# A change to a kernel

A Trainium2 kernel in raw Bass. Each change is traced through the code before it is run; then its result is given, and at the end why.

## The inputs

From the reference program:

~~~python
kernel_name = 'mk_seq_postln_d1_jaxref_r8_2b4ec6'
~~~

The reference program's inputs, by name, type and shape:

~~~text
L0_attn_hidden_states: float32 [8, 1024, 128]
L0_attn_q_w: float32 [1024, 128]
L0_attn_k_w: float32 [256, 128]
L0_attn_v_w: float32 [256, 128]
L0_attn_o_w: float32 [128, 1024]
L0_attn_dw_r: float32 [128, 1, 7]
L0_attn_pw_r: float32 [128, 128]
L0_attn_dw_i: float32 [128, 1, 7]
L0_attn_pw_i: float32 [128, 128]
L0_attn_gate_w: float32 [128, 128]
L0_attn_alpha_raw: float32 [1]
L0_ffn_centroid: float32 [8, 128]
L0_ffn_Wg: float32 [8, 128, 342]
L0_ffn_bg: float32 [8, 342]
L0_ffn_W1: float32 [8, 128, 342]
L0_ffn_b1: float32 [8, 342]
L0_ffn_W2: float32 [8, 342, 128]
L0_ffn_b2: float32 [8, 128]
~~~

## The kernel

This version passes the check below. Parts that the changes do not touch are left out, as marked.

~~~python
from contextlib import ExitStack
import numpy as np
import concourse.bass as bass
from concourse import mybir
P = 128
B, SEQ, D = 8, 1024, 128
C = 64
NC = SEQ // C
FR, FI = C // 2 + 1, C // 2
LOW = 4
HR, HI = FR - LOW, FI - LOW
KS = 7
NH, NKV, HD = 16, 4, 64
NHP = NH // 2
TB = SEQ // P
NT = B * TB
LT = NC * LOW
E, HF, TOPK = 8, 342, 2
HG = HF // 3
NPAIR = E * (E - 1) // 2
EPS = 1e-5
ROW = 144
RD = D + E
UNITS = TOPK * NT + NPAIR - 1
ITER = (UNITS + 1) // 2
SETTLE = ITER - NT
UPAD = 2 * ITER
WE = 4 * HF + 6 * D
W2 = 4 * HF
GATS = 4
# ... lines 31 to 33 left out
U32 = mybir.dt.uint32
I32 = mybir.dt.int32
ALU = mybir.AluOpType
ACT = mybir.ActivationFunctionType
AX = mybir.AxisListType.X
BIG = 3.0e38
MAGIC = 0x5F3759DF
def pair_order():
    out = []
    for a in range(E - 1):
        rest = list(range(a + 1, E))
        out += [(a, b) for b in (rest if a % 2 == 0 else rest[::-1])]
    return out
# ... lines 47 to 76 left out
def resident_constants():
# ... lines 78 to 85 left out
    parts["rev"] = np.tile(E - np.arange(E), (P, 1))
    parts["iota"] = np.tile(np.arange(P), (P, 1))
    parts["unit"] = np.tile(np.arange(UPAD), (P, 1))
    parts["part"] = np.arange(P)[:, None]
    parts["tstart"] = np.arange(P)[:, None] * P
    parts["tend"] = np.arange(P)[:, None] * P + P
    parts["ev"] = np.tile(np.arange(E), (P, 1))
    return parts
def packed(parts):
    cols, at = {}, 0
    for k, v in parts.items():
        cols[k] = (at, at + v.shape[1])
        at += v.shape[1]
    return np.concatenate(list(parts.values()), axis=1).astype(np.float32), cols
def program(nc, x, qw, kw, vw, ow, dwr, pwr, dwi, pwi, gw, alpha, cent, Wg, bg, W1, b1, W2, b2, cst1, cst2, out):
    c1, c2 = packed(constants())[1], packed(resident_constants())[1]
    n1, n2 = cst1.shape[1], cst2.shape[1]
    rows_dram = nc.dram_tensor("rows_dram", (NT * P, RD), F32).ap()
# ... lines 104 to 106 left out
    with ctx:
        def sb(name, shape, dt=F32):
            return ctx.enter_context(nc.sbuf_tensor(name, shape, dt))
        ps = ctx.enter_context(nc.psum_tensor("ps", [P, 8, 512], F32))
# ... lines 111 to 118 left out
        idx = sb("idx", [P, NT], U32)
        steptab = sb("steptab", [1, ITER, 8], I32)
        phase1(nc, locals())
        phase2(nc, locals())
def phase1(nc, g):
# ... lines 124 to 126 left out
    with ctx:
        def sb(name, shape, dt=F32):
            return ctx.enter_context(nc.sbuf_tensor(name, shape, dt))
        def sem(name):
            return ctx.enter_context(nc.semaphore(name))
# ... lines 132 to 150 left out
        XF = sb("XF", [P, NC, C])
        XR, XI = XF[:, :, 0:FR], XF[:, :, FR:C]
        XL = sb("XL", [P, 2, 2, LT])
        YR = sb("YR", [P, NC, HR])
        YI = sb("YI", [P, NC, HI])
        G = sb("G", [P, 2, TB, C])
        QB = sb("QB", [P, 2, NHP, 2, LT])
        kT = sb("kT", [P, NKV, 2, LT])
        VB = sb("VB", [P, 2, NKV, 2, HD])
        xln = sb("xln", [P, 2, LT])
        gate = sb("gate", [P, NC])
        gtan = sb("gtan", [P, NC])
        Sb = sb("Sb", [P, 2, NHP, LT])
        Pb = sb("Pb", [P, 2, NHP, LT])
        mx = sb("mx", [P, 2, NHP])
        sm = sb("sm", [P, 2, NHP])
        rs = sb("rs", [P, 2, NHP])
        PT = sb("PT", [P, 2, NKV, P])
        OT = sb("OT", [P, NKV, 2, 2, LT])
        VT = sb("VT", [P, TB, 2, C])
        Vs = sb("Vs", [P, TB, D])
        x1T = sb("x1T", [P, TB, P])
        bn = sb("bn", [P, TB, 6])
        mv = sb("mv", [P, TB, 2])
        vh = sb("vh", [P, TB])
        y0 = sb("y0", [P, TB])
        ya = sb("ya", [P, TB])
        yb = sb("yb", [P, TB])
        c15 = sb("c15", [P, TB])
        c0 = sb("c0", [P, TB])
        nmr = sb("nmr", [P, TB])
        c128 = sb("c128", [P, TB])
        st = sb("st", [P, 2 * HF + 3 * D])
        stl = sb("stl", [P, 2 * HF])
        st2 = st[0:HG + 1, 2 * HF:2 * HF + 3 * D].rearrange("p (k d) -> p k d", k=3)
        raw = VT[:, :, :, :].rearrange("p a i b -> p (a i b)")
        raw2 = Vs[:, :, :].rearrange("p a b -> p (a b)")
        raw3 = x1T[:, :, :].rearrange("p a b -> p (a b)")
        s = {k: sem("p1_" + k) for k in (
            "const_in", "ct_zero", "top_two", "raw_in", "raw3_in", "x_in", "xres_in", "w_in", "rows_out", "prep_mm", "prep_cp", "prep_cst", "prep_al", "dw_in",
            "dft_done", "proj_done", "s_done", "pt_done", "ot_done", "a_done", "vt_done", "pw_done",
            "z_done", "t_done", "r_done", "mean_done",
            "xr_ev", "q_ev", "k_ev", "v_ev", "gelu_done", "pt_ev", "ot_ev", "exp_done", "vs_ev", "gate_done", "tan_done",
            "x1t_ev", "whi_done", "wsub_done", "xln_ev", "st_zero",
            "xl_done", "conv", "conv_done", "max_done", "sub_done", "sum_done", "rec_done", "al_done", "vg_done", "zs_done",
            "bn_done", "bn_seen", "mv_done", "seed_done", "x1_done", "lg_ev", "sq_done", "wlo_done",
            "pn_done", "c15_done", "newton", "rstd_done")}
        preps = []
        qr = raw.rearrange("p (j d) -> p j d", j=8)
        owr = raw2.rearrange("p (k h a e) -> p k h a e", k=NKV, a=2, h=2)
        kvr = raw3.rearrange("p (j d) -> p j d", j=8)
        for j in range(8):
            preps.append((qr[:, j, :], P))
        for j in range(8):
            preps.append((raw2[:, j * P:(j + 1) * P], P))
        for j in range(8):
            preps.append((kvr[0:E if j == 7 else P, j, :], E if j == 7 else P))
        def steps(eng, step):
            step(0, True, False, False)
            step(1, True, True, False)
            step(2, True, True, True)
            with eng.Fori(3, B) as s_:
                step(s_, True, True, True)
            step(B, False, True, True)
            step(B + 1, False, False, True)
        block = ctx.enter_context(nc.Block())
        @block.sync
        def _(sp):
            sp.dma_start(qr, g["qw"].rearrange("(j p) d -> p j d", p=P)).then_inc(s["raw_in"], 16)
            for h in range(2):
                for a in range(2):
                    sp.dma_start(owr[:, :, h, a, :], g["ow"].rearrange("o (k a h e) -> a h o k e", k=NKV, a=2, h=2)[a, h])\
                      .then_inc(s["raw_in"], 16)
            sp.dma_start(kvr[:, 0:2, :], g["kw"].rearrange("(j p) d -> p j d", p=P)).then_inc(s["raw3_in"], 16)
            sp.dma_start(kvr[:, 2:4, :], g["vw"].rearrange("(j p) d -> p j d", p=P)).then_inc(s["raw3_in"], 16)
            sp.dma_start(kvr[:, 4, :], g["pwr"]).then_inc(s["raw3_in"], 16)
            sp.dma_start(kvr[:, 5, :], g["pwi"]).then_inc(s["raw3_in"], 16)
            sp.dma_start(kvr[:, 6, :], g["gw"]).then_inc(s["raw3_in"], 16)
            sp.dma_start(kvr[0:E, 7, :], g["cent"]).then_inc(s["raw3_in"], 16)
            def step(t, X, Y, T):
                if X:
                    sp.wait_ge(s["dft_done"], 2 * t)
                    sp.dma_start(xt[:, :, :], x_t[bass.ds(t, 1), :, :, :].rearrange("b p j d -> p (b j) d")).then_inc(s["x_in"], 16)
                    if Y:
                        sp.wait_ge(s["whi_done"], 2 * t)
                        sp.wait_ge(s["wlo_done"], 2 * t)
                    else:
                        sp.wait_ge(s["st_zero"], 1)
                    e = bass.ds(t, 1)
                    sp.dma_start(st[:, 0:HF], g["Wg"][e, :, :].rearrange("a d h -> d (a h)")).then_inc(s["w_in"], 16)
                    sp.dma_start(st[:, HF:2 * HF], g["W1"][e, :, :].rearrange("a d h -> d (a h)")).then_inc(s["w_in"], 16)
                    sp.dma_start(st2[0:HG, :, :], g["W2"][e, :, :].rearrange("a (k p) d -> p (a k) d", p=HG)).then_inc(s["w_in"], 16)
                    sp.dma_start(st2[HG:HG + 1, 0, :], g["b2"][e, :]).then_inc(s["w_in"], 16)
                    for w, a in enumerate((g["Wg"], g["W1"])):
                        last = a[e, D - 1:D, :].rearrange("a d h -> (a d) h").broadcast_to((P, HF))
                        sp.dma_start(stl[:, w * HF:(w + 1) * HF], last).then_inc(s["w_in"], 16)
                if T:
                    sp.wait_ge(s["x1_done"], TB * (t - 1))
                    sp.dma_start(rows_t[bass.ds(t - 2, 1), :, :, 0:D].rearrange("b p j d -> p (b j) d"), x1s[:, :, :]).then_inc(s["rows_out"], 16)
                if Y:
                    if T:
                        sp.wait_ge(s["x1_done"], TB * (t - 1))
                    sp.dma_start(xres[:, :, :], x_t[bass.ds(t - 1, 1), :, :, :].rearrange("b p j d -> p (b j) d")).then_inc(s["xres_in"], 16)
            steps(sp, step)
            sp.wait_ge(s["rows_out"], 16 * B)
# ... lines 256 to 268 left out
                def turned(h):
                    pe.wait_ge(s["x1t_ev"], 2 * (t - 2) + h)
                    for j in range(4):
                        mm = pe.transpose(ps[:, 7, j * P:(j + 1) * P], x1s[:, 4 * h + j, :], ident)
                    mm.then_inc(s["t_done"], 1)
# ... lines 274 to 374 left out
        def _(act):
# ... lines 376 to 400 left out
            def step(t, X, Y, T):
                def turned(h):
                    act.wait_ge(s["t_done"], 2 * (t - 2) + h + 1)
                    act.wait_ge(s["r_done"], t - 2)
                    nc.scalar.activation(x1T[:, 4 * h:4 * h + 4, :].rearrange("p j m -> p (j m)"), ps[:, 7, :], ACT.Copy).then_inc(s["x1t_ev"], 1)
                def gelu(b, i, first):
                    y, n = ((YR, HR), (YI, HI))[i]
                    act.wait_ge(s["conv_done"], 2 * b + i + 1)
                    if not first:
                        act.wait_ge(s["pw_done"], 2 * b)
                    nc.scalar.activation(G[:, i, :, 0:2 * n], y[:, :, :].rearrange("p (j c) f -> p j (c f)", c=2), ACT.Gelu).then_inc(s["gelu_done"], 1)
# ... lines 412 to 450 left out
                if T:
# ... lines 452 to 454 left out
                    for j in range(TB):
                        nc.scalar.activation(x1s[:, j, :], xres[:, j, :], ACT.Identity, bias=nmr[:, j:j + 1], scale=y0[:, j:j + 1]).then_inc(s["x1_done"], 1)
                if X:
                    act.wait_ge(s["wsub_done"], t + 1)
# ... lines 459 to 462 left out
                def softmax(i):
                    act.wait_ge(s["sub_done"], 2 * t + i + 1)
                    nc.scalar.activation(Sb[:, i, :, :], Sb[:, i, :, :], ACT.Exp, scale=1.0 / 8).then_inc(s["exp_done"], 1)
# ... lines 466 to 496 left out
        def _(dve):
# ... lines 498 to 513 left out
            def conv(t, i, first, taps):
                y, x, n, off = ((YR, XR, HR, LOW), (YI, XI, HI, LOW - 1))[i]
                for k in taps:
                    m = n - k
                    src = x[:, :, off:off + m]
                    w = dw[:, i, KS - 1 - k:KS - k]
                    if k == 0:
                        if not first:
                            dve.wait_ge(s["gelu_done"], 2 * t - 1 + i)
                        v.tensor_scalar(y[:, :, :], src, w, None, ALU.mult).then_inc(s["conv"], 1)
                    else:
                        dve.wait_ge(s["conv"], 14 * t + 7 * i + k)
                        ins = v.scalar_tensor_tensor(out=y[:, :, k:n], in0=src, scalar=w, in1=y[:, :, k:n], op0=ALU.mult, op1=ALU.add)
                        ins.then_inc(s["conv"], 1)
                if KS - 1 in taps:
                    dve.wait_ge(s["conv"], 14 * t + 7 * i + 7)
                    dve.sem_inc(s["conv_done"], 1)
            def logits(t):
                dve.wait_ge(s["r_done"], t - 1)
                v.tensor_copy(lg[:, bass.ds((t - 2) * TB, TB), :], ps[:, 7, :].rearrange("p (j c) -> p j c", j=TB)[:, :, 0:E]).then_inc(s["lg_ev"], 1)
            def finish(t, first, T):
                dve.wait_ge(s["bn_done"], TB * t)
                if not first:
                    dve.wait_ge(s["sq_done"], t - 1)
                dve.sem_inc(s["bn_seen"], 1)
                for j in range(TB):
                    v.bn_aggr(mv[:, j, :], bn[:, j, :]).then_inc(s["mv_done"], 1)
                dve.wait_ge(s["mv_done"], TB * t)
                v.tensor_scalar(vh[:, :], mv[:, :, 1], EPS, None, ALU.add).then_inc(s["seed_done"], 1)
                dve.wait_ge(s["seed_done"], 4 * (t - 1) + 1)
                v.tensor_scalar(ya[:, :].bitcast(I32), vh[:, :].bitcast(I32), 1, None, ALU.arith_shift_right).then_inc(s["seed_done"], 1)
                dve.wait_ge(s["seed_done"], 4 * (t - 1) + 2)
                v.tensor_scalar(y0[:, :].bitcast(I32), ya[:, :].bitcast(I32), -1, MAGIC, ALU.mult, ALU.add).then_inc(s["seed_done"], 1)
                v.tensor_scalar(vh[:, :], vh[:, :], 0.5, None, ALU.mult).then_inc(s["seed_done"], 1)
                if T:
                    logits(t)
            def step(t, X, Y, T):
                if X:
                    if Y:
                        dve.wait_ge(s["proj_done"], 4 * t)
                        dve.wait_ge(s["mean_done"], t)
                        dve.wait_ge(s["xln_ev"], t)
                    dve.wait_ge(s["xr_ev"], 2 * (t + 1))
                    for d in range(2):
                        for i in range(2):
                            ins = v.tensor_copy(XL[:, i, d, :].rearrange("p (c f) -> p c f", f=LOW)[:, :, i:LOW],
                                                (XR, XI)[i][:, :, 0:LOW - i]).then_inc(s["xl_done"], 1)
                if T:
                    early = isinstance(t, int) and t == 2
                    finish(t - 1, early, not early)
                if X:
                    conv(t, 0, not Y, range(KS))
                if Y:
                    dve.wait_ge(s["gate_done"], t)
                    if T:
                        dve.wait_ge(s["vt_done"], 2 * (t - 1))
                    for h in range(2):
                        dve.wait_ge(s["pw_done"], 2 * (t - 1) + h + 1)
                        for i, n in enumerate((HR, HI)):
                            ins = v.tensor_tensor(VT[:, 4 * h:4 * h + 4, i, 0:2 * n].rearrange("p j (c f) -> p j c f", c=2),
                                                  ps[:, h, i * 4 * C:(i + 1) * 4 * C].rearrange("p (j m) -> p j m", j=4)[:, :, 0:2 * n].rearrange("p j (c f) -> p j c f", c=2),
                                                  gate[:, 8 * h:8 * h + 8].rearrange("p (j c) -> p j c", c=2).unsqueeze(3).broadcast_to((P, 4, 2, n)), ALU.mult)
                        ins.then_inc(s["vg_done"], 1)
                if X:
                    conv(t, 1, not Y, range(0, 2))
                if Y:
                    dve.wait_ge(s["a_done"], t)
                    dve.wait_ge(s["xln_ev"], t)
                    for i, (first, n) in enumerate(((2 * HI, LOW), (2 * HR, LOW - 1))):
                        ins = v.scalar_tensor_tensor(out=VT[:, :, 1 - i, first:C].rearrange("p j (c f) -> p j c f", c=2),
                                                     in0=ps[:, 6, i * LT:(i + 1) * LT].rearrange("p (j c f) -> p j c f", c=2, f=LOW)[:, :, :, LOW - n:LOW],
                                                     scalar=al[:, 0:1],
                                                     in1=xln[:, i, :].rearrange("p (j c f) -> p j c f", c=2, f=LOW)[:, :, :, LOW - n:LOW],
                                                     op0=ALU.mult, op1=ALU.subtract)
                    ins.then_inc(s["al_done"], 1)
                def scores(i):
                    dve.wait_ge(s["s_done"], 2 * t + i + 1)
                    sc = ps[:, 4 + i, :].rearrange("p (n k) -> p n k", n=NHP)
                    v.tensor_reduce(mx[:, i, :], sc, AX, ALU.max).then_inc(s["max_done"], 1)
                    dve.wait_ge(s["max_done"], 2 * t + i + 1)
                    if Y:
                        dve.wait_ge(s["pn_done"], 2 * t)
                    v.tensor_tensor(Sb[:, i, :, :], sc, mx[:, i, :].unsqueeze(2).broadcast_to((P, NHP, LT)), ALU.subtract).then_inc(s["sub_done"], 1)
                if X:
                    scores(0)
# ... lines 599 to 601 left out
                if X:
                    for i in range(2):
                        dve.wait_ge(s["exp_done"], 2 * t + i + 1)
                        v.tensor_reduce(sm[:, i, :], Sb[:, i, :, :], AX, ALU.add).then_inc(s["sum_done"], 1)
                        dve.wait_ge(s["sum_done"], 2 * t + i + 1)
                        v.reciprocal(rs[:, i, :], sm[:, i, :]).then_inc(s["rec_done"], 1)
                        if i == 0:
                            conv(t, 1, not Y, range(4, 5))
                if Y:
                    dve.wait_ge(s["xres_in"], 16 * t)
                    if T:
                        dve.wait_ge(s["x1_done"], TB * (t - 1))
                    for h in range(2):
                        dve.wait_ge(s["z_done"], 2 * (t - 1) + h + 1)
                        xr = xres[:, 4 * h:4 * h + 4, :].rearrange("p j d -> p (j d)")
                        v.scalar_tensor_tensor(out=xr, in0=xr, scalar=2.0, in1=ps[:, 2 + h, :], op0=ALU.mult, op1=ALU.add).then_inc(s["zs_done"], 1)
                if X:
                    conv(t, 1, not Y, range(5, KS))
                if Y:
                    for j in range(TB):
                        if j % 4 == 0:
                            dve.wait_ge(s["zs_done"], 2 * (t - 1) + j // 4 + 1)
                        v.bn_stats(bn[:, j, :], xres[:, j, :]).then_inc(s["bn_done"], 1)
                if T and not Y:
                    dve.wait_ge(s["lg_ev"], B - 1)
                    dve.wait_ge(s["sq_done"], B - 1)
                    links = [0]
                    def link(ins):
                        links[0] += 1
                        ins.then_inc(s["top_two"], 1)
                        dve.wait_ge(s["top_two"], links[0])
                    top_two(nc, g, 0, (B - 1) * TB, link)
                    logits(t)
            steps(dve, step)
        @block.gpsimd
        def _(pool):
            v = nc.gpsimd
            v.memset(c0[:, :], 0.0)
            v.memset(c128[:, :], float(D))
            v.memset(c15[:, :], 1.5).then_inc(s["c15_done"], 1)
            pool.wait_ge(s["c15_done"], 1)
            def step(t, X, Y, T):
                if X:
                    pool.wait_ge(s["w_in"], 96 * (t + 1))
                    v.tensor_tensor(st[:, 0:2 * HF], st[:, 0:2 * HF], stl[:, :], ALU.subtract).then_inc(s["wsub_done"], 1)
                    pool.wait_ge(s["whi_done"], 2 * (t + 1))
                    e = bass.ds(t, 1)
                    v.tensor_tensor(wts[:, e, 2 * HF:4 * HF].rearrange("p a h -> p (a h)"), st[:, 0:2 * HF],
                                    wts[:, e, 0:2 * HF].rearrange("p a h -> p (a h)").bitcast(F32), ALU.subtract).then_inc(s["wlo_done"], 1)
                    w2 = wts[0:HG + 1, e, W2:WE].rearrange("p a (k w d) -> p (a k) w d", k=3, w=2)
                    v.tensor_tensor(w2[:, :, 1, :], st2[:, :, :], w2[:, :, 0, :].bitcast(F32), ALU.subtract).then_inc(s["wlo_done"], 1)
                    for i in range(2):
                        pool.wait_ge(s["rec_done"], 2 * t + i + 1)
                        if Y:
                            pool.wait_ge(s["pt_done"], 2 * t)
                        v.tensor_tensor(Pb[:, i, :, :], Sb[:, i, :, :], rs[:, i, :].unsqueeze(2).broadcast_to((P, NHP, LT)), ALU.mult).then_inc(s["pn_done"], 1)
                if Y:
                    pool.wait_ge(s["seed_done"], 4 * t)
                    for n in range(3):
                        v.tensor_tensor(ya[:, :], y0[:, :], y0[:, :], ALU.mult).then_inc(s["newton"], 1)
                        pool.wait_ge(s["newton"], 15 * (t - 1) + 4 * n + 1)
                        v.tensor_tensor(yb[:, :], ya[:, :], vh[:, :], ALU.mult).then_inc(s["newton"], 1)
                        pool.wait_ge(s["newton"], 15 * (t - 1) + 4 * n + 2)
                        v.tensor_tensor(yb[:, :], c15[:, :], yb[:, :], ALU.subtract).then_inc(s["newton"], 1)
                        pool.wait_ge(s["newton"], 15 * (t - 1) + 4 * n + 3)
                        ins = v.tensor_tensor(y0[:, :], y0[:, :], yb[:, :], ALU.mult).then_inc(s["newton"], 1)
                        pool.wait_ge(s["newton"], 15 * (t - 1) + 4 * n + 4)
                    v.tensor_tensor(ya[:, :], mv[:, :, 0], y0[:, :], ALU.mult).then_inc(s["newton"], 1)
                    pool.wait_ge(s["newton"], 15 * (t - 1) + 13)
                    v.tensor_tensor(nmr[:, :], c0[:, :], ya[:, :], ALU.subtract).then_inc(s["rstd_done"], 1)
                    pool.wait_ge(s["rstd_done"], t)
                    v.tensor_tensor(ya[:, :], y0[:, :], y0[:, :], ALU.mult).then_inc(s["newton"], 1)
                    v.tensor_tensor(yb[:, :], mv[:, :, 1], c128[:, :], ALU.mult).then_inc(s["newton"], 1)
                    pool.wait_ge(s["newton"], 15 * t)
                    v.tensor_tensor(sq[:, bass.ds((t - 1) * TB, TB)], ya[:, :], yb[:, :], ALU.mult).then_inc(s["sq_done"], 1)
            steps(pool, step)
def phase2(nc, g):
    with ExitStack() as ctx:
        xs = ctx.enter_context(nc.sbuf_tensor("xs", [P, NT, ROW], F32))
        def sem(name):
            return ctx.enter_context(nc.semaphore(name))
        gat = tuple(sem("gat%d" % i) for i in range(GATS))
        placed = sem("placed")
        block = ctx.enter_context(nc.Block())
        g = dict(g, xs=xs, gat=gat, placed=placed, sem=sem, block=block)
        route(nc, g)
        experts(nc, g)
def top_two(nc, g, lo, hi, link):
    v = nc.vector
    lg, sq, cn, dist, eq, oh1, oh2, m1, m2, km = (g[k] for k in ("lg", "sq", "cn", "dist", "eq", "oh1", "oh2", "m1", "m2", "km"))
    rev = g["cr"][:, g["c2"]["rev"][0]:g["c2"]["rev"][1]]
    def part(a):
        return a[:, lo:hi, :]
    def over_e(a):
        return a[:, lo:hi].unsqueeze(2).broadcast_to((P, hi - lo, E))
    def over_t(a):
        return a.unsqueeze(1).broadcast_to((P, hi - lo, E))
    link(v.tensor_tensor(part(dist), part(lg), over_t(cn[:, :]), ALU.add))
    link(v.tensor_tensor(part(dist), part(dist), over_e(sq), ALU.add))
    link(v.tensor_scalar(part(dist), part(dist), 1e-12, None, ALU.max))
    for m, oh in ((m1, oh1), (m2, oh2)):
        link(v.tensor_reduce(m[:, lo:hi], part(dist), AX, ALU.max))
# ... lines 704 to 707 left out
        if m is m1:
            link(v.scalar_tensor_tensor(out=part(dist), in0=part(oh), scalar=-BIG, in1=part(dist), op0=ALU.mult, op1=ALU.add))
def route(nc, g):
    ps, cr, ident, c2, lg, sq, cn, rows_t, idx, steptab, wts, xs, gat, placed, block = (
        g[k] for k in ("ps", "cr", "ident", "c2", "lg", "sq", "cn", "rows_t", "idx", "steptab", "wts", "xs", "gat", "placed", "block"))
    order = pair_order()
    NP = len(order)
    QUARTER = NP * NT // 4
    assert NP * NT == 4 * QUARTER and QUARTER <= 512
    with ExitStack() as ctx:
        def sb(name, shape, dt=F32):
            return ctx.enter_context(nc.sbuf_tensor(name, shape, dt))
        def sem(name):
            return g["sem"]("rt_" + name)
        def con(name, rows=P):
            return cr[0:rows, c2[name][0]:c2[name][1]]
# ... lines 724 to 727 left out
        OH = sb("OH", [P, NP * NT], BF16)
# ... lines 729 to 735 left out
        pos = sb("pos", [P, NT])
        posi = sb("posi", [P, NT], I32)
        hii = sb("hii", [P, NT], I32)
        hif = sb("hif", [P, NT])
        TQ = 4
        NQ = NT // TQ
# ... lines 742 to 761 left out
        parts = nc.dram_tensor("bias_parts", (2, E, 2 * HF), F32R).ap()
# ... lines 763 to 771 left out
        def _(dve):
            v = nc.vector
            n = [0]
            def link(ins):
                n[0] += 1
                ins.then_inc(s_d, 1)
                dve.wait_ge(s_d, n[0])
            def over_e(a):
                return a.unsqueeze(2).broadcast_to((P, NT, E))
            def over_t(a):
                return a.unsqueeze(1).broadcast_to((P, NT, E))
            v.tensor_copy(trimb[:, :], con("trim"))
            top_two(nc, g, (B - 1) * TB, NT, link)
            v.sem_inc(s_w, 1)
            link(v.tensor_tensor(maskT[:, :, :].rearrange("p e t -> p t e"), oh1[:, :, :], oh2[:, :, :], ALU.add))
            at = 0
            for a in range(E - 1):
                w = E - 1 - a
                if a % 2 == 0:
                    ins = v.tensor_tensor(OH[:, at * NT:(at + w) * NT].rearrange("p (b t) -> p b t", b=w),
                                          maskT[:, a:a + 1, :].broadcast_to((P, w, NT)), maskT[:, a + 1:E, :], ALU.mult)
                else:
                    for k in range(w):
                        ins = v.tensor_tensor(OH[:, (at + k) * NT:(at + k + 1) * NT], maskT[:, a, :], maskT[:, E - 1 - k, :], ALU.mult)
                at += w
            ins.then_inc(s_oh, 1)
            dve.wait_ge(s_sq, 2)
            v.tensor_tensor(df[:, :], s2[:, :], s1[:, :], ALU.subtract).then_inc(s_df, 1)
            dve.wait_ge(s_one, 1)
            dve.wait_ge(s_mm, 2)
            for c in range(4):
                link(v.tensor_tensor_scan(csum[:, c * QUARTER:(c + 1) * QUARTER], onesf[:, :], ps[:, 4 + c, 0:QUARTER],
                                          0.0 if c == 0 else csum[:, c * QUARTER - 1:c * QUARTER], ALU.mult, ALU.add))
            v.memset(Sn[:, 0:1], 0.0)
            cv = csum[0:NT, :].rearrange("p (a t) -> p a t", t=NT)
            v.tensor_copy(Sn[:, 1:NP], cv[:, 0:NP - 1, NT - 1])
            link(v.tensor_copy(En[:, :], cv[:, :, NT - 1]))
            link(v.tensor_scalar(pr[:, :], Sn[:, :], con("tend", NT), None, ALU.is_lt))
            link(v.scalar_tensor_tensor(out=pr[:, :], in0=En[:, :], scalar=con("tstart", NT), in1=pr[:, :], op0=ALU.is_gt, op1=ALU.mult))
            link(v.tensor_tensor(pb[:, :], En[:, :], Sn[:, :], ALU.is_gt))
            v.tensor_tensor(pr[:, :], pr[:, :], pb[:, :], ALU.mult).then_inc(s_pr, 1)
            for c in range(4):
                ins = v.tensor_tensor(posm[:, c * QUARTER:(c + 1) * QUARTER], csum[:, c * QUARTER:(c + 1) * QUARTER], ps[:, c, 0:QUARTER], ALU.add)
            link(ins)
            link(v.tensor_tensor(posm[:, :], posm[:, :], OH[:, :], ALU.mult))
            link(v.tensor_reduce(pos[:, :], posm[:, :].rearrange("p (a t) -> p t a", t=NT), AX, ALU.add))
            link(v.tensor_copy(posi[:, :], pos[:, :]))
            link(v.tensor_scalar(hii[:, :], posi[:, :], 7, None, ALU.arith_shift_right))
            link(v.tensor_copy(hif[:, :], hii[:, :]))
            v.tensor_copy(hib[:, :], hif[:, :])
            link(v.scalar_tensor_tensor(out=lob[:, :], in0=hif[:, :], scalar=-float(P), in1=pos[:, :], op0=ALU.mult, op1=ALU.add))
            dve.wait_ge(s_ex, 1)
            link(v.tensor_scalar(dn[:, :], ew[:, :], 1.0, None, ALU.add))
            link(v.reciprocal(w1[:, :], dn[:, :]))
            link(v.tensor_tensor(w2[:, :], w1[:, :], ew[:, :], ALU.mult))
            link(v.tensor_tensor(we[:, :, :], oh1[:, :, :], over_e(w1[:, :]), ALU.mult))
            link(v.tensor_tensor(eq[:, :, :], oh2[:, :, :], over_e(w2[:, :]), ALU.mult))
            v.tensor_tensor(we[:, :, :], we[:, :, :], eq[:, :, :], ALU.add).then_inc(s_we, 1)
            dve.wait_ge(s_prc, 1)
            link(v.tensor_copy(prT[:, :], ps[0:NP, 4, 0:NT]))
            v.sem_inc(s_nd, 1)
            dve.wait_ge(s_prc, 2)
            link(v.tensor_scalar(need[:, :], ps[0:NT, 5, 0:E], 0.0, None, ALU.is_gt))
            v.sem_inc(s_nd, 1)
            dve.wait_ge(s_prc, 3)
            link(v.tensor_reduce(ubase[:, :], ps[0:NT, 6, 0:E], AX, ALU.add))
            link(v.tensor_tensor_scan(uinc[:, :], onese[:, :], need[:, :], ubase[:, 0:1], ALU.mult, ALU.add))
            link(v.tensor_tensor(upos[:, :], uinc[:, :], need[:, :], ALU.mult))
            link(v.tensor_scalar(upos[:, :], upos[:, :], -1.0, None, ALU.add))
            for e in range(E):
                v.tensor_scalar(uhot[:, e, :], con("unit", NT), upos[:, e:e + 1], None, ALU.is_equal)
            v.tensor_copy(ulhs[:, :, 0], con("part", NT).broadcast_to((NT, E)))
            v.tensor_copy(ulhs[:, :, 1], con("ev", NT))
            v.tensor_scalar(ulhs[:, :, 2], con("ev", NT), -float(E), None, ALU.add).then_inc(s_u, 1)
            dve.wait_ge(s_io, 2)
            for c in range(4):
                part = slice(c * NQ // 4, (c + 1) * NQ // 4)
                def over_m(a, m):
                    return a.rearrange("p (c j) -> p c j", j=TQ)[:, part, :].unsqueeze(2).broadcast_to((P, NQ // 4, m, TQ))
                def over_c(m):
                    return io4[:, 0:m, :].unsqueeze(1).broadcast_to((P, NQ // 4, m, TQ))
# ... lines 853 to 858 left out
            def fields(f):
                return steptab[:, :, f:f + 2]
            def unit(a):
                return a.rearrange("p (i u) -> p i u", u=2)
# ... lines 863 to 871 left out
            dve.wait_ge(s_wd, 16 * B)
            v.scalar_tensor_tensor(out=idx[:, :], in0=inv[:, NT:], scalar=float(P), in1=inv[:, 0:NT], op0=ALU.mult, op1=ALU.add).then_inc(placed, 1)
        @block.scalar
        def _(act):
            act.wait_ge(s_w, 1)
            nc.scalar.activation(s1[:, :], m1[:, :], ACT.Sqrt).then_inc(s_sq, 1)
            nc.scalar.activation(s2[:, :], m2[:, :], ACT.Sqrt).then_inc(s_sq, 1)
            act.wait_ge(s_df, 1)
            nc.scalar.activation(ew[:, :], df[:, :], ACT.Exp).then_inc(s_ex, 1)
            for c in range(4):
                part = slice(c * NQ // 4, (c + 1) * NQ // 4)
                act.wait_ge(s_hi, c + 1)
                nc.scalar.activation(hihot[:, part, 0, :, :], hieq[:, part, :, :], ACT.Copy, scale=con("part")).then_inc(s_hip, 1)
        @block.gpsimd
        def _(pool):
            v = nc.gpsimd
            v.memset(onesf[:, :], 1.0)
            v.memset(onesb[:, :], 1.0)
            v.memset(onese[:, :], 1.0)
            v.memset(zb[:, :], 0.0).then_inc(s_one, 1)
            pool.wait_ge(s_oh, 1)
            v.tensor_copy(iob[:, :], con("iota")[:, 0:NT]).then_inc(s_io, 1)
            v.tensor_copy(io4[:, :, :], con("iota").unsqueeze(2).broadcast_to((P, P, TQ))).then_inc(s_io, 1)
            pool.wait_ge(s_bin, 32)
            v.tensor_copy(bhi[:, :], braw[:, :]).then_inc(s_bsplit, 1)
            pool.wait_ge(s_bsplit, 1)
            v.tensor_tensor(blo[:, :], braw[:, :], bhi[:, :].bitcast(F32), ALU.subtract).then_inc(s_bsplit, 1)
            for k, part in enumerate((bhi, blo)):
                pool.wait_ge(s_bsplit, k + 1)
                pool.dma_start(parts[k], part[:, :]).then_inc(s_bout, 16)
            pool.wait_ge(s_bout, 32)
            for k in range(2):
                pool.dma_start(wts[D - 1:D, :, 2 * k * HF:2 * (k + 1) * HF], parts[k:k + 1]).then_inc(s_bout, 16)
            v.memset(xs[:, 0, RD:ROW], 0.0)
            pool.wait_ge(placed, 1)
            for k in range(GATS):
                v.indirect_dma_start(xs[:, k, 0:RD], None, g["rows_dram"], bass.IndirectOffsetOnAxis(idx[:, k:k + 1], 0)).then_inc(gat[k], 16)
        @block.tensor
        def _(pe):
            pe.wait_ge(s_one, 1)
            pe.wait_ge(s_oh, 1)
            for w, b in ((trimb, 0), (onesb, 4)):
                for c in range(4):
                    mm = pe.matmul(ps[:, b + c, 0:QUARTER], w[:, :], OH[:, c * QUARTER:(c + 1) * QUARTER], start=True, stop=True)
                mm.then_inc(s_mm, 1)
            pe.wait_ge(s_pr, 1)
            pe.transpose(ps[0:NP, 4, 0:NT], pr[:, :], ident[0:NT, 0:NT]).then_inc(s_prc, 1)
            pe.wait_ge(s_nd, 1)
            pe.matmul(ps[0:NT, 5, 0:E], prT[:, :], con("inc", NP), start=True, stop=True).then_inc(s_prc, 1)
            pe.wait_ge(s_nd, 2)
            pe.matmul(ps[0:NT, 6, 0:E], con("tri", NT)[:, 0:NT], need[:, :], start=True, stop=True).then_inc(s_prc, 1)
            pe.wait_ge(s_u, 1)
            for f, b in enumerate((4, 5, 7)):
                for e in range(E):
                    mm = pe.matmul(ps[0:1, b, 0:UPAD], ulhs[:, e, f:f + 1], uhot[:, e, :], start=(e == 0), stop=(e == E - 1))
            mm.then_inc(s_tab, 1)
            pe.matmul(ps[:, 0, 0:2 * NT], zb[:, :], zb[:, :], start=True, stop=False)
            for c in range(4):
                pe.wait_ge(s_hot, c + 1)
                pe.wait_ge(s_hip, c + 1)
                pe.wait_ge(s_hit, c + 1)
                for t in range(c * NT // 4, (c + 1) * NT // 4):
                    pe.matmul(ps[:, 0, 0:2 * NT], lohot[:, t // TQ, :, t % TQ], hihot[:, t // TQ, :, :, t % TQ].rearrange("p b m -> p (b m)"),
                              start=False, stop=False)
            pe.matmul(ps[:, 0, 0:2 * NT], zb[:, :], zb[:, :], start=False, stop=True).then_inc(s_inv, 1)
            for _ in range(2):
                pe.matmul(ps[:, 6, :], ident, cr[:, 0:512], start=True, stop=True)
        @block.sync
        def _(sp):
            sp.dma_start(braw[:, 0:HF], g["bg"]).then_inc(s_bin, 16)
            sp.dma_start(braw[:, HF:], g["b1"]).then_inc(s_bin, 16)
            sp.wait_ge(s_we, 1)
            for b in range(B):
                sp.dma_start(rows_t[b][:, :, D:RD], we[:, b * TB:(b + 1) * TB, :]).then_inc(s_wd, 16)
def finish_groups():
    groups, k = [], 0
    while k < NT:
        n = 8 if k < NT - 16 else 4 if k < NT - 4 else 2
        groups.append((k, n))
        k += n
    return groups
def experts(nc, g):
# ... lines 954 to 956 left out
    GAHEAD, TAHEAD = 4, 2
    DONE = SETTLE + 3
    groups = finish_groups()
    group_of = [b for b, (_, n) in enumerate(groups) for _ in range(n)]
    with ExitStack() as ctx:
        def sb(name, shape, dt=F32):
            return ctx.enter_context(nc.sbuf_tensor(name, shape, dt))
# ... lines 964 to 971 left out
        mv = sb("mv2", [P, 2, 8, 2])
        nrm = sb("nrm", [P, 2, 8])
        y0 = sb("y02", [P, 2, 8])
        va, vh, ya, yb = (sb(k + "2", [P, 8]) for k in ("va", "vh", "ya", "yb"))
# ... lines 976 to 982 left out
        XTOP, WTOP, RTOP = (NT - 1) * P, (E - 1) * WE, (NT - 1) * ROW
        def offsets(engine, i, first, tops):
            why = "the table's values are offsets of tiles and experts that exist"
            vals = nc.values_load_multi_w_load_instructions(
                steptab[0:1, i, first:first + len(tops)], engines=(engine,),
                min_val=0, max_val=max(tops), skip_runtime_bounds_check_because=why)[1]
            return [nc.s_assert_within(x, 0, top, skip_runtime_bounds_check_because=why) for x, top in zip(vals, tops)]
        LAST = ITER + 1
        @block.gpsimd
        def _(pool):
            v = nc.gpsimd
            def gather(k):
                pool.wait_ge(gat[k % GATS], 16 * (k // GATS))
                v.indirect_dma_start(xs[:, k, 0:RD], None, rows, bass.IndirectOffsetOnAxis(idx[:, k:k + 1], 0)).then_inc(gat[k % GATS], 16)
            def scatter(k):
                pool.wait_ge(s["ys_done"], k + 1)
                v.indirect_dma_start(out_rows, bass.IndirectOffsetOnAxis(idx[:, k:k + 1], 0), xs[:, k, 0:D], None).then_inc(s["scattered"], 16)
            sent = 0
            for t in range(-1, LAST + 1):
                i = t + 1
                if 0 <= i < ITER:
                    off = offsets(mybir.EngineType.Pool, i, 0, [XTOP] * 2)
                    if i == 0:
                        pool.wait_ge(s["prep"], 4)
                    for u in range(2):
                        pool.wait_ge(s["xh_done"], 2 * i + u + 1)
                        v.tensor_tensor(xl[0:D - 1, i % 2, u, :], xT[0:D - 1, bass.ds(off[u], P)],
                                        xh[0:D - 1, i % 2, u, :].bitcast(F32), ALU.subtract).then_inc(s["xl_done"], 1)
                if GATS <= t + GAHEAD < NT:
                    gather(t + GAHEAD)
                for n in range(1 if t + GAHEAD < NT else 2):
                    if sent < NT and normed_by(groups, group_of, sent, DONE) < t:
                        scatter(sent)
                        sent += 1
            for k in range(sent, NT):
                scatter(k)
            pool.wait_ge(s["scattered"], 16 * NT)
        @block.tensor
        def _(pe):
            def up(t, w, w1):
                for u in range(2):
                    if w == 0:
                        pe.wait_ge(s["xh_done"], 2 * t + u + 1)
                    for k, (a, b) in enumerate(((xh, 0), (xh, 2 * HF), (xl, 0))):
                        if w == 0 and k == 2:
                            pe.wait_ge(s["xl_done"], 2 * t + u + 1)
                        mm = pe.matmul(ps[:, 2 * w + u, 0:HF], a[:, t % 2, u, :], wflat[:, bass.ds(w1[u] + (b + w * HF), HF)],
                                       start=(k == 0), stop=(k == 2))
                return mm
            def turn(t):
                for u in range(2):
                    for k in range(3):
                        mm = pe.transpose(ps[0:HG, 4 + u, k * P:(k + 1) * P], h[:, t % 2, u, k * HG:(k + 1) * HG], ident)
                return mm
            def down(t, w1):
                if t:
                    pe.wait_ge(s["acc_done"], 4 * t)
                for u in range(2):
                    for k in range(3):
                        n, at = HG + 1 if k == 0 else HG, w1[u] + (W2 + 2 * k * D)
                        pe.matmul(ps[:, 6 + u, 0:2 * D], hh[0:n, t % 2, u, k, :], w2flat[0:n, bass.ds(at, 2 * D)], start=(k == 0), stop=False)
                        mm = pe.matmul(ps[:, 6 + u, 0:D], hl[0:n, t % 2, u, k, :], w2flat[0:n, bass.ds(at, D)], start=False, stop=(k == 2))
                    mm.then_inc(s["c_done"], 1)
            w1 = {}
            for t in range(-TAHEAD, LAST + 1):
                k, b = t + TAHEAD, t - 1
                if 1 <= t < ITER:
                    pe.wait_ge(s["sg_done"], t)
                if 1 <= k <= NT:
                    pe.wait_ge(s["xT_done"], k)
                if k < NT:
                    pe.wait_ge(gat[k % GATS], 16 * (k // GATS + 1))
                    pe.transpose(ps[:, 1, 3 * P:4 * P], xs[:, k, 0:D], ident).then_inc(s["t_done"], 1)
                if 0 <= t < ITER:
                    if t == 0:
                        w1[0] = offsets(mybir.EngineType.PE, 0, 6, [WTOP] * 2)
                        pe.wait_ge(s["prep"], 4)
                    up(t, 0, w1[t]).then_inc(s["g_done"], 1)
                if 0 <= t < ITER:
                    if t:
                        pe.wait_ge(s["h_done"], t)
                    up(t, 1, w1[t]).then_inc(s["a_done"], 1)
                if 0 <= t < ITER - 1:
                    w1[t + 1] = offsets(mybir.EngineType.PE, t + 1, 6, [WTOP] * 2)
                if 0 <= b < ITER:
                    if b:
                        pe.wait_ge(s["hl_done"], b)
                    pe.wait_ge(s["h_done"], b + 1)
                    turn(b).then_inc(s["b_done"], 1)
                if t >= 2:
                    if t == LAST:
                        pe.wait_ge(s["hl_done"], ITER)
                    down(t - 2, w1[t - 2])
        @block.scalar
        def _(act):
            def normed(k):
                b = group_of[k]
                j = k - groups[b][0]
                act.wait_ge(s["nrm_done"], b + 1)
                nc.scalar.activation(xs[:, k, 0:D], xs[:, k, 0:D], ACT.Identity, bias=nrm[:, b % 2, j:j + 1],
                                     scale=y0[:, b % 2, j:j + 1]).then_inc(s["ys_done"], 1)
            sent = 0
            for t in range(-TAHEAD, LAST + 1):
                i, k, b = t + 1, t + TAHEAD, t - 1
                if 0 <= i < ITER:
                    off = offsets(mybir.EngineType.Activation, i, 0, [XTOP] * 2)
                    act.wait_ge(s["xT_done"], min(i + 1, NT))
                    if i == 0:
                        act.wait_ge(s["prep"], 4)
                    if i >= 2:
                        act.wait_ge(s["a_done"], i - 1)
                    for u in range(2):
                        nc.scalar.activation(xh[0:D - 1, i % 2, u, :], xT[0:D - 1, bass.ds(off[u], P)], ACT.Copy).then_inc(s["xh_done"], 1)
                n = 0
                while sent < NT and n < 2 and normed_by(groups, group_of, sent, DONE) <= t:
                    normed(sent)
                    sent += 1
                    n += 1
                if 0 <= t < ITER:
                    act.wait_ge(s["g_done"], t + 1)
                    if t:
                        act.wait_ge(s["h_done"], t)
                    nc.scalar.activation(sg[:, :, :], ps[:, 0:2, 0:HF], ACT.Silu).then_inc(s["sg_done"], 1)
                if k < NT:
                    act.wait_ge(s["t_done"], k + 1)
                    if t >= 0:
                        act.wait_ge(s["g_done"], t + 1)
                    nc.scalar.activation(xT[:, k * P:(k + 1) * P], ps[:, 1, 3 * P:4 * P], ACT.Copy).then_inc(s["xT_done"], 1)
                if 0 <= b < ITER:
                    act.wait_ge(s["b_done"], b + 1)
                    nc.scalar.activation(hh[0:HG, b % 2, :, :, :].rearrange("p u k m -> p u (k m)"), ps[0:HG, 4:6, 0:3 * P],
                                         ACT.Copy).then_inc(s["hh_done"], 1)
            for k in range(sent, NT):
                normed(k)
        @block.vector
        def _(dve):
# ... lines 1119 to 1124 left out
            links = [0]
            def after(ins):
                links[0] += 1
                ins.then_inc(s["norm"], 1)
            def settled():
                dve.wait_ge(s["norm"], links[0])
# ... lines 1131 to 1168 left out
            def norm(t):
                b, j = at
                if b == len(groups):
                    return
                k0, n = groups[b]
                if j < n and t < k0 + j + DONE:
                    return
                at[:] = [b + 1, 0] if piece(b, j) else [b, j + 1]
            for t in range(LAST + 1):
# ... lines 1178 to 1186 left out
                if 0 <= b < ITER:
                    dve.wait_ge(s["hh_done"], b + 1)
                    v.tensor_tensor(hl[0:HG, b % 2, :, :, :].rearrange("p u k m -> p u (k m)"), ps[0:HG, 4:6, 0:3 * P],
                                    hh[0:HG, b % 2, :, :, :].rearrange("p u k m -> p u (k m)").bitcast(F32), ALU.subtract).then_inc(s["hl_done"], 1)
                norm(t)
                if c >= 0:
                    for u in range(2):
                        dve.wait_ge(s["c_done"], 2 * c + u + 1)
                        row = xsflat[:, bass.ds(off[u], D)]
                        for k in range(2):
                            if 4 * c + 2 * u + k:
                                dve.wait_ge(s["acc_done"], 4 * c + 2 * u + k)
                            v.scalar_tensor_tensor(out=row, in0=ps[:, 6 + u, k * D:(k + 1) * D], scalar=xsflat[:, bass.ds(off[2 + u], 1)], in1=row,
                                                   op0=ALU.mult, op1=ALU.add).then_inc(s["acc_done"], 1)
                            norm(t)
            while at[0] < len(groups):
                norm(LAST + DONE)
def normed_by(groups, group_of, k, done):
    k0, n = groups[group_of[k]]
    return max(k0 + n - 1 + done + 5, k - 1 + done + 5)
_INS = ["L0_attn_hidden_states", "L0_attn_q_w", "L0_attn_k_w", "L0_attn_v_w", "L0_attn_o_w", "L0_attn_dw_r", "L0_attn_pw_r",
        "L0_attn_dw_i", "L0_attn_pw_i", "L0_attn_gate_w", "L0_attn_alpha_raw", "L0_ffn_centroid", "L0_ffn_Wg", "L0_ffn_bg",
        "L0_ffn_W1", "L0_ffn_b1", "L0_ffn_W2", "L0_ffn_b2"]
_OUTS = [((B, SEQ, D), "float32")]
def kernel(**inputs):
# ... lines 1212 to 1215 left out
    for name in _INS:
        a = np.ascontiguousarray(inputs[name])
        arrays[f"in_{name}_dram"] = a
        args.append(nc.dram_tensor(f"in_{name}_dram", a.shape, mybir.dt.from_np(a.dtype), kind="ExternalInput").ap())
    for name, a in (("tables", packed(constants())[0]), ("resident_tables", packed(resident_constants())[0])):
        arrays[name] = a
        args.append(nc.dram_tensor(name, a.shape, F32, kind="ExternalInput").ap())
    for i, (shape, dtype) in enumerate(_OUTS):
        args.append(nc.dram_tensor(f"out_{i}_dram", shape, mybir.dt.from_np(np.dtype(dtype)), kind="ExternalOutput").ap())
# ... lines 1225 to 1228 left out
~~~

## The check

Each version is built for the chip and then run in the instruction-level simulator with its race detector on. The run must end, and the outputs must be finite and agree with the reference within bounds. A version can fail by a data race, a semaphore race, a deadlock, NaN or inf, wrong values, a read of memory that it has not written, or a refusal by the build. The simulator fills memory that was never written with NaN and refuses most reads of bytes that still belong to an earlier tile.

## Change 1, to the kernel above

~~~diff
--- before.py
+++ after.py
@@ -178,6 +178,8 @@
         yb = sb("yb", [P, TB])
         c15 = sb("c15", [P, TB])
         c0 = sb("c0", [P, TB])
+        cm = sb("cm", [P, TB])
+        ve = sb("ve", [P, TB])
         nmr = sb("nmr", [P, TB])
         c128 = sb("c128", [P, TB])
         st = sb("st", [P, 2 * HF + 3 * D])
@@ -539,12 +541,8 @@
                 for j in range(TB):
                     v.bn_aggr(mv[:, j, :], bn[:, j, :]).then_inc(s["mv_done"], 1)
                 dve.wait_ge(s["mv_done"], TB * t)
-                v.tensor_scalar(vh[:, :], mv[:, :, 1], EPS, None, ALU.add).then_inc(s["seed_done"], 1)
-                dve.wait_ge(s["seed_done"], 4 * (t - 1) + 1)
-                v.tensor_scalar(ya[:, :].bitcast(I32), vh[:, :].bitcast(I32), 1, None, ALU.arith_shift_right).then_inc(s["seed_done"], 1)
-                dve.wait_ge(s["seed_done"], 4 * (t - 1) + 2)
-                v.tensor_scalar(y0[:, :].bitcast(I32), ya[:, :].bitcast(I32), -1, MAGIC, ALU.mult, ALU.add).then_inc(s["seed_done"], 1)
-                v.tensor_scalar(vh[:, :], vh[:, :], 0.5, None, ALU.mult).then_inc(s["seed_done"], 1)
+                v.tensor_scalar(ve[:, :], mv[:, :, 1], EPS, None, ALU.add).then_inc(s["seed_done"], 1)
+                v.tensor_scalar(vh[:, :], mv[:, :, 1], EPS, 0.5, ALU.add, ALU.mult).then_inc(s["seed_done"], 1)
                 if T:
                     logits(t)
             def step(t, X, Y, T):
@@ -637,6 +635,7 @@
         def _(pool):
             v = nc.gpsimd
             v.memset(c0[:, :], 0.0)
+            v.memset(cm[:, :], -0.5)
             v.memset(c128[:, :], float(D))
             v.memset(c15[:, :], 1.5).then_inc(s["c15_done"], 1)
             pool.wait_ge(s["c15_done"], 1)
@@ -656,23 +655,24 @@
                             pool.wait_ge(s["pt_done"], 2 * t)
                         v.tensor_tensor(Pb[:, i, :, :], Sb[:, i, :, :], rs[:, i, :].unsqueeze(2).broadcast_to((P, NHP, LT)), ALU.mult).then_inc(s["pn_done"], 1)
                 if Y:
-                    pool.wait_ge(s["seed_done"], 4 * t)
-                    for n in range(3):
-                        v.tensor_tensor(ya[:, :], y0[:, :], y0[:, :], ALU.mult).then_inc(s["newton"], 1)
-                        pool.wait_ge(s["newton"], 15 * (t - 1) + 4 * n + 1)
-                        v.tensor_tensor(yb[:, :], ya[:, :], vh[:, :], ALU.mult).then_inc(s["newton"], 1)
-                        pool.wait_ge(s["newton"], 15 * (t - 1) + 4 * n + 2)
-                        v.tensor_tensor(yb[:, :], c15[:, :], yb[:, :], ALU.subtract).then_inc(s["newton"], 1)
-                        pool.wait_ge(s["newton"], 15 * (t - 1) + 4 * n + 3)
-                        ins = v.tensor_tensor(y0[:, :], y0[:, :], yb[:, :], ALU.mult).then_inc(s["newton"], 1)
-                        pool.wait_ge(s["newton"], 15 * (t - 1) + 4 * n + 4)
+                    pool.wait_ge(s["seed_done"], 2 * t)
+                    v.tensor_tensor(y0[:, :], ve[:, :], cm[:, :], ALU.pow).then_inc(s["newton"], 1)
+                    pool.wait_ge(s["newton"], 8 * (t - 1) + 1)
+                    v.tensor_tensor(ya[:, :], y0[:, :], y0[:, :], ALU.mult).then_inc(s["newton"], 1)
+                    pool.wait_ge(s["newton"], 8 * (t - 1) + 2)
+                    v.tensor_tensor(yb[:, :], ya[:, :], vh[:, :], ALU.mult).then_inc(s["newton"], 1)
+                    pool.wait_ge(s["newton"], 8 * (t - 1) + 3)
+                    v.tensor_tensor(yb[:, :], c15[:, :], yb[:, :], ALU.subtract).then_inc(s["newton"], 1)
+                    pool.wait_ge(s["newton"], 8 * (t - 1) + 4)
+                    v.tensor_tensor(y0[:, :], y0[:, :], yb[:, :], ALU.mult).then_inc(s["newton"], 1)
+                    pool.wait_ge(s["newton"], 8 * (t - 1) + 5)
                     v.tensor_tensor(ya[:, :], mv[:, :, 0], y0[:, :], ALU.mult).then_inc(s["newton"], 1)
-                    pool.wait_ge(s["newton"], 15 * (t - 1) + 13)
+                    pool.wait_ge(s["newton"], 8 * (t - 1) + 6)
                     v.tensor_tensor(nmr[:, :], c0[:, :], ya[:, :], ALU.subtract).then_inc(s["rstd_done"], 1)
                     pool.wait_ge(s["rstd_done"], t)
                     v.tensor_tensor(ya[:, :], y0[:, :], y0[:, :], ALU.mult).then_inc(s["newton"], 1)
                     v.tensor_tensor(yb[:, :], mv[:, :, 1], c128[:, :], ALU.mult).then_inc(s["newton"], 1)
-                    pool.wait_ge(s["newton"], 15 * t)
+                    pool.wait_ge(s["newton"], 8 * t)
                     v.tensor_tensor(sq[:, bass.ds((t - 1) * TB, TB)], ya[:, :], yb[:, :], ALU.mult).then_inc(s["sq_done"], 1)
             steps(pool, step)
 def phase2(nc, g):
~~~

### Trace

1. The hunks in order.
 - Two SBUF tensors `cm` and `ve`, each [P, 8] fp32, 32 bytes per partition.
 - `finish` on VectorE: four `seed_done` increments and two self-waits become two increments and no self-wait. `ve` and `vh` are written; `ya` and `y0` are no longer written there.
 - Pool: a memset of `cm` to -0.5 between the memsets of `c0` and `c128`.
 - Pool `step`, part Y: the wait goes from `4 * t` to `2 * t`; three Newton rounds become one `ALU.pow` and one round; `newton` goes from 15 to 8 counts per batch. Touched: `y0`, `ya`, `yb`, `nmr`, `sq`.

2. Count of `seed_done`. `steps` runs t = 0, 1, 2, the Fori over 3..7, then 8 and 9. VectorE calls `finish(t - 1, ...)` at T, so at t = 2..9, giving arguments 1..8. Each adds 2, so the value after `finish(n)` is 2n. Pool has Y at t = 1..8 and waits 2, 4, ..., 16. At t = 1 the 2 comes from `finish(1)`; at t = 5 the 10 from `finish(5)`; at t = 8 the 16 from `finish(8)` in VectorE's step 9. Every value is reached exactly, and 2t needs both increments of that batch. The printed waits on `seed_done` are only this one; left-out parts of `step` could hold others, and nothing is guessed about them.

3. Count of `newton` for t = 1: pow gives 1, wait `8 * (t - 1) + 1` = 1; square 2, wait 2; times `vh` 3, wait 3; 1.5 minus 4, wait 4; product 5, wait 5; mean times `y0` 6, wait 6. `nmr` increments `rstd_done` instead, wait t = 1. Then the second square is 7 and variance times 128 is 8, and the wait is `8 * t` = 8. At t = 5 the range is 33 to 40, at t = 8 it is 57 to 64. All increments are by Pool itself, and each wait follows its increment in program order, so no wait is unreachable and none can be met by a later batch.

4. Does anything run on VectorE before its input has landed? The removed waits protected `vh` to `ya` and `ya` to `y0`, a chain of same-engine read-after-write. The Trainium skill's VectorE page warns that such a chain needs a semaphore, since DRAIN does not make it safe. The replacements are
 `v.tensor_scalar(ve[:, :], mv[:, :, 1], EPS, None, ALU.add)` and
 `v.tensor_scalar(vh[:, :], mv[:, :, 1], EPS, 0.5, ALU.add, ALU.mult)`.
 Both read `mv` only, and `dve.wait_ge(s["mv_done"], TB * t)` stands before them. Neither reads the other's output. The old in-place halving of `vh` is gone too. No self-wait is owed.

5. Can `finish(t)` overwrite `ve`, `vh` or `mv` while Pool still uses the previous batch's? For t at least 2, `dve.wait_ge(s["sq_done"], t - 1)` comes first. `sq_done` reaches t-1 on completion of Pool's last instruction for that batch. Before issuing it Pool waited `newton` up to 8(t-1), which covers the pow read of `ve`, the `vh` read and both `mv` reads. For `finish(1)`, `first` is true and no earlier batch exists. These three buffers are safe.

6. The moved write is `y0`: its first write was on VectorE and is now Pool's pow. Who may still be reading the old value? ScalarE, in `scale=y0[:, j:j + 1]` with `x1_done`. At Pool step t the batch is t-1, and ScalarE's prior reads are for batch t-2, finished at `x1_done` = TB*(t-1). VectorE in step t, under Y and T, executes `dve.wait_ge(s["x1_done"], TB * (t - 1))`, before step t+1 calls `finish(t)`, whose increments Pool awaits. For t = 2 that is 8, for t = 5 it is 32, for t = 8 it is 56 in `step(B, False, True, True)`. At t = 1 there is no earlier reader. The same chain covers `nmr`, read as `bias`. So the read-to-write order on `y0` runs ScalarE to VectorE to Pool by semaphores.

7. Could ScalarE read a half-refined `y0`? The final write is `newton` 8(t-1)+5, waited for before the mean product, and `nmr` raises `rstd_done` later still. ScalarE's wait before `x1s` is in left-out lines 452 to 454. `rstd_done` still rises by one per batch, after the last write of `y0`, so its meaning is unchanged. The later square only reads `y0`.

8. Reuse of `ya` and `yb` on Pool. The second square writes `ya` after `nmr` read it, with `pool.wait_ge(s["rstd_done"], t)` between. `yb` for variance times 128 is written after `y0 * yb` completed at count 5. Across batches, `sq` reads `ya` and `yb`; the next write of `ya` lies behind `seed_done` 2(t+1), hence behind `sq_done` t. VectorE no longer touches `ya`, which removes a cross-engine writer rather than adding one.

9. Is `cm` written before the first pow? Its memset stands before the `c15` memset, whose increment Pool awaits with `pool.wait_ge(s["c15_done"], 1)`. The increment is not on `cm` itself. The Trainium skill's TensorE page calls GPSIMD strict FIFO per Q7 core, and its GPSIMD page says that core k serves partitions 16k to 16k+15 of every instruction, while warning that consecutive Pool instructions are no barrier between cores. Memset and pow here use the same partitions on both sides, so each core reads what it wrote. Completion of the later `c15` memset on all eight cores therefore follows each core's `cm` share.

10. Operands of the pow: all three are SBUF fp32 [P, 8], partition start 0; Pool touches no PSUM. Whether `ALU.pow` is accepted in Pool's `tensor_tensor` is the open point: the Trainium skill does not say. The Q7 cores run software kernels, so no printed rule of datapath width stands against it. The operand count and shapes match the neighbouring Pool instructions. This remains a residual chance of a build refusal.

11. Values. `ve` is variance plus 1e-5, positive, so the power -0.5 is finite. `vh` is 0.5*(var + eps), the same number as before. One round computes y*(1.5 - 0.5*v*y*y) and squares the relative error of the pow seed: a seed good to 1e-3 ends near 1.5e-6. The former bit-trick seed with three rounds ended near fp32 rounding. `sq` uses y0 squared times 128 times the variance, and `nmr` uses mean times `y0`, both unchanged in form. Routing ties could flip only through last-bit differences, an improbable break.

12. Space: 64 bytes more per partition in phase 1; the total cannot be formed from the printed lines, and the growth is small.

13. Weighing: counts, removed waits and moved writes all close. The riskiest new access is Pool's pow write of `y0` against ScalarE's `scale=y0` reads, closed by VectorE's `dve.wait_ge(s["x1_done"], TB * (t - 1))` ahead of `finish`'s increments. What remains is acceptance of `ALU.pow` on Pool, which would show as a refusal. The forecast is a pass.

Verdict before the run: it passes the check (chance of passing: 85 in 100).

### Result

The version passed the check. It also gave the right result on a Trainium2 chip.

## Why change 1 passed

A near version failed with a data race:

~~~text
RaceCondition: Single-core race (core 0)
READ(c128) without proper synchronization with prior op WRITE(c128) which is Pool instruction #6, but this READ is only synchronized with Pool instructions through #4.
Prior Instruction I-1628 :  PL Memset out=[dt.float32@c128_set:[[8, 128], [1, 8]]] mode=Const constant=1124073472 
Current Instruction I-1630 :  PL TensorTensor out=[dt.float32@nmr_set:[[8, 128], [1, 8]]] in=[dt.float32@c128_set:[[8, 128], [1, 8]], dt.float32@c128_set:[[8, 128], [1, 8]]] op=AluOpType.pow 
~~~

From that version to this one (the hunks that bear on the fault; 2 others are left out):

~~~diff
--- before.py
+++ after.py
@@ -638,7 +636,7 @@
             v = nc.gpsimd
             v.memset(c0[:, :], 0.0)
+            v.memset(cm[:, :], -0.5)
             v.memset(c128[:, :], float(D))
             v.memset(c15[:, :], 1.5).then_inc(s["c15_done"], 1)
-            v.tensor_tensor(nmr[:, :], c128[:, :], c128[:, :], ALU.pow)
             pool.wait_ge(s["c15_done"], 1)
             def step(t, X, Y, T):
@@ -658,21 +656,22 @@
                         v.tensor_tensor(Pb[:, i, :, :], Sb[:, i, :, :], rs[:, i, :].unsqueeze(2).broadcast_to((P, NHP, LT)), ALU.mult).then_inc(s["pn_done"], 1)
                 if Y:
-                    pool.wait_ge(s["seed_done"], 4 * t)
-                    for n in range(3):
-                        v.tensor_tensor(ya[:, :], y0[:, :], y0[:, :], ALU.mult).then_inc(s["newton"], 1)
-                        pool.wait_ge(s["newton"], 15 * (t - 1) + 4 * n + 1)
-                        v.tensor_tensor(yb[:, :], ya[:, :], vh[:, :], ALU.mult).then_inc(s["newton"], 1)
-                        pool.wait_ge(s["newton"], 15 * (t - 1) + 4 * n + 2)
-                        v.tensor_tensor(yb[:, :], c15[:, :], yb[:, :], ALU.subtract).then_inc(s["newton"], 1)
-                        pool.wait_ge(s["newton"], 15 * (t - 1) + 4 * n + 3)
-                        ins = v.tensor_tensor(y0[:, :], y0[:, :], yb[:, :], ALU.mult).then_inc(s["newton"], 1)
-                        pool.wait_ge(s["newton"], 15 * (t - 1) + 4 * n + 4)
+                    pool.wait_ge(s["seed_done"], 2 * t)
+                    v.tensor_tensor(y0[:, :], ve[:, :], cm[:, :], ALU.pow).then_inc(s["newton"], 1)
+                    pool.wait_ge(s["newton"], 8 * (t - 1) + 1)
+                    v.tensor_tensor(ya[:, :], y0[:, :], y0[:, :], ALU.mult).then_inc(s["newton"], 1)
+                    pool.wait_ge(s["newton"], 8 * (t - 1) + 2)
+                    v.tensor_tensor(yb[:, :], ya[:, :], vh[:, :], ALU.mult).then_inc(s["newton"], 1)
+                    pool.wait_ge(s["newton"], 8 * (t - 1) + 3)
+                    v.tensor_tensor(yb[:, :], c15[:, :], yb[:, :], ALU.subtract).then_inc(s["newton"], 1)
+                    pool.wait_ge(s["newton"], 8 * (t - 1) + 4)
+                    v.tensor_tensor(y0[:, :], y0[:, :], yb[:, :], ALU.mult).then_inc(s["newton"], 1)
+                    pool.wait_ge(s["newton"], 8 * (t - 1) + 5)
                     v.tensor_tensor(ya[:, :], mv[:, :, 0], y0[:, :], ALU.mult).then_inc(s["newton"], 1)
-                    pool.wait_ge(s["newton"], 15 * (t - 1) + 13)
+                    pool.wait_ge(s["newton"], 8 * (t - 1) + 6)
                     v.tensor_tensor(nmr[:, :], c0[:, :], ya[:, :], ALU.subtract).then_inc(s["rstd_done"], 1)
                     pool.wait_ge(s["rstd_done"], t)
                     v.tensor_tensor(ya[:, :], y0[:, :], y0[:, :], ALU.mult).then_inc(s["newton"], 1)
                     v.tensor_tensor(yb[:, :], mv[:, :, 1], c128[:, :], ALU.mult).then_inc(s["newton"], 1)
-                    pool.wait_ge(s["newton"], 15 * t)
+                    pool.wait_ge(s["newton"], 8 * t)
                     v.tensor_tensor(sq[:, bass.ds((t - 1) * TB, TB)], ya[:, :], yb[:, :], ALU.mult).then_inc(s["sq_done"], 1)
             steps(pool, step)
~~~

The likeliest break was the first Pool read of a constant set by memset on Pool itself. In this version the pow reads `cm`, and `v.memset(cm[:, :], -0.5)` stands before `v.memset(c15[:, :], 1.5).then_inc(s["c15_done"], 1)`; `pool.wait_ge(s["c15_done"], 1)` follows before any step. The wait on the later memset covers the earlier ones.

The near version shows what that line prevents. It issued `v.tensor_tensor(nmr[:, :], c128[:, :], c128[:, :], ALU.pow)` between the `c15` memset and the wait. The checker reported READ(c128) against the Memset of `c128`: the write is Pool instruction #6, while the read was synchronized only through #4. This version drops that line, so `c128` is first read after the wait.

The rule that decides, from the message: on Pool, program order alone does not order a read after a write; a semaphore wait or an explicit drain must cover the write. The GPSIMD page asks for such a wait only where a different core wrote the partitions. Here operands start alike, so by that page each core reads its own share; the message is stricter.

The shortened chain keeps a wait between each write and the Pool read of its result: `newton` rises by 8 per batch, `seed_done` by 2, and the two changed instructions of `finish` read only `mv`, after the wait on `mv_done`.

The trace in hindsight. Step 9 decided it: it named the first read of `cm` and closed it with the `c15_done` wait, the protection the near version's pow lacked. The counts in steps 2 and 3 recompute: `seed_done` 16 and `newton` 64 at t = 8.

Step 13 is a weighing: it put the riskiest access at `y0`, while the near run's fault was in the memset-to-pow order, which step 9 had closed for this version.

The result settles the open doubts: the build took `ALU.pow` on Pool, and values held in the simulator and on the chip. Step 7 rested on the left-out wait before `x1s`; steps 10 and 11 rested partly on guesses about pow's acceptance and accuracy.

To carry over. When an edit adds a Pool instruction that reads a constant set by a Pool memset, check that a semaphore wait or an explicit drain covering that memset stands before the read; the checker does not accept Pool program order.
